# A change to a kernel

A Trainium2 kernel in Tile. Each change is traced through the code before it is run; then its result is given, and at the end why.

## The inputs

The reference program's inputs, by name, type and shape:

~~~text
x: float32 [2, 1024, 256]
cond_1024: float32 [2, 256]
L0_cond_Wx: float32 [256, 1024]
L0_cond_Wh: float32 [256, 1024]
L0_cond_b: float32 [1024]
L1_cond_W_router: float32 [8, 512]
L1_cond_router_bias: float32 [8]
L1_cond_s_w1: float32 [2, 512, 256]
L1_cond_s_w3: float32 [2, 512, 256]
L1_cond_s_w2: float32 [2, 256, 512]
L1_cond_r_w1: float32 [8, 256, 256]
L1_cond_r_w2: float32 [8, 256, 256]
~~~

## The kernel

This version passes the check below.

~~~python
from contextlib import ExitStack
import concourse.bass as bass
import concourse.tile as tile
from concourse import mybir
from concourse.masks import make_identity
from concourse._compat import with_exitstack
F32 = mybir.dt.float32
AF = mybir.ActivationFunctionType
ALU = mybir.AluOpType
AX = mybir.AxisListType
PSUM = bass.MemoryType.PSUM
P = 128
N = 2
T = 1024
D = 256
K = D // P
Q = 4
ROWS = P // Q
TB = ROWS // N
E = 8
HR = 256
NS = 2
HS = 512
TOP_K = 2
TOK = 512
SUB = TOK // P
NBLK = N * T // TOK
NTILE = N * T // P
@with_exitstack
def lstm_moe_kernel(
    ctx: ExitStack,
    tc: tile.TileContext,
    xT: bass.AP,
    condT: bass.AP,
    wx: bass.AP,
    wh: bass.AP,
    b: bass.AP,
    wrT: bass.AP,
    rbias: bass.AP,
    s_w1T: bass.AP,
    s_w3T: bass.AP,
    s_w2T: bass.AP,
    r_w1T: bass.AP,
    r_w2T: bass.AP,
    out: bass.AP,
):
    nc = tc.nc
    const = ctx.enter_context(tc.tile_pool(name="const", bufs=1))
    wx_sb = const.tile([P, K, 4 * D], F32, name="wx_sb")
    wh_sb = const.tile([P, K, 4 * D], F32, name="wh_sb")
    cond_sb = const.tile([P, K, N], F32, name="cond_sb")
    xT_sb = const.tile([P, K, T, N], F32, name="xT_sb")
    b_sb = const.tile([P, 4 * D], F32, name="b_sb")
    one_sb = const.tile([P, ROWS], F32, name="one_sb")
    nc.vector.memset(b_sb, 0.0)
    nc.vector.memset(one_sb, 0.0)
    nc.vector.memset(one_sb[0:1, :], 1.0)
    xT_v = xT.rearrange("(k p) t n -> p k t n", p=P)
    nc.sync.dma_start(out=b_sb[0:1, :], in_=b)
    nc.sync.dma_start(out=cond_sb, in_=condT.rearrange("(k p) n -> p k n", p=P))
    for k in range(K):
        nc.sync.dma_start(out=wx_sb[:, k, :], in_=wx[k * P : (k + 1) * P, :])
        nc.scalar.dma_start(out=wh_sb[:, k, :], in_=wh[k * P : (k + 1) * P, :])
    for q in range(4):
        for k in range(K):
            cols = slice(q * T // 4, (q + 1) * T // 4)
            nc.sync.dma_start(out=xT_sb[:, k, cols, :], in_=xT_v[:, k, cols, :])
    wr_sb = const.tile([P, 2 * K, E], F32, name="wr_sb")
    rb_sb = const.tile([P, E], F32, name="rb_sb")
    w1_sb = const.tile([P, K, NS * HS], F32, name="w1_sb")
    w3_sb = const.tile([P, K, NS * HS], F32, name="w3_sb")
    w2_sb = const.tile([P, NS * HS // P, D], F32, name="w2_sb")
    r1_sb = const.tile([P, K, E * HR], F32, name="r1_sb")
    r2_sb = const.tile([P, E * HR // P, D], F32, name="r2_sb")
    nc.sync.dma_start(out=wr_sb, in_=wrT.rearrange("(k p) e -> p k e", p=P))
    nc.sync.dma_start(out=rb_sb, in_=rbias.to_broadcast([P, E]))
    nc.sync.dma_start(out=w1_sb, in_=s_w1T.rearrange("(k p) f -> p k f", p=P))
    nc.sync.dma_start(out=w3_sb, in_=s_w3T.rearrange("(k p) f -> p k f", p=P))
    nc.sync.dma_start(out=w2_sb, in_=s_w2T.rearrange("(c p) d -> p c d", p=P))
    nc.sync.dma_start(out=r1_sb, in_=r_w1T.rearrange("(k p) f -> p k f", p=P))
    nc.sync.dma_start(out=r2_sb, in_=r_w2T.rearrange("(c p) d -> p c d", p=P))
    ident = const.tile([P, P], F32, name="ident")
    make_identity(nc, ident)
    x2T = const.tile([P, K, N, T], F32, name="x2T")
    with tc.tile_pool(name="gates_ps", bufs=2, space=PSUM) as gates_ps, tc.tile_pool(
        name="step", bufs=3
    ) as stepp:
        SLOT = K * ROWS
        DIAG = SLOT + N
        hs, diags = [], []
        for i in range(2):
            flat = const.tile([P, TB * DIAG], F32, name=f"h{i}")
            nc.gpsimd.memset(flat, 0.0)
            hs.append(
                flat[:, : TB * SLOT].rearrange("p (u k r) -> p u k r", k=K, r=ROWS)
            )
            diags.append(flat.rearrange("p (u s) -> p u s", s=DIAG))
        def h_at(t):
            return hs[t // TB % 2][:, t % TB]
        def h_cols(t):
            u = t % TB
            return h_at(t)[:, :, N * u : N * (u + 1)]
        def project(grp):
            ps = gates_ps.tile([P, 4, K, 32], F32, name="ps")
            for k in range(-1, K):
                for q in range(Q):
                    cols = slice(q * D, (q + 1) * D)
                    nc.tensor.matmul(
                        ps[q * ROWS : (q + 1) * ROWS],
                        one_sb if k < 0 else xT_sb[:, k, grp * TB : (grp + 1) * TB, :],
                        b_sb[:, cols] if k < 0 else wx_sb[:, k, cols],
                        start=(k < 0),
                        stop=False,
                        skip_group_check=True,
                    )
            return ps
        def residual(grp, u0, u1):
            t0 = grp * TB - 1
            for n in range(N):
                h_n = diags[grp % 2][:, u0:u1, n : n + ROWS + 1 : ROWS]
                nc.gpsimd.tensor_add(
                    x2T[:, :, n, t0 + u0 : t0 + u1],
                    xT_sb[:, :, t0 + u0 : t0 + u1, n],
                    h_n.rearrange("p u k -> p k u"),
                )
        nc.vector.tensor_copy(h_cols(0), cond_sb)
        c_prev = stepp.tile([P, K, N], F32, name="c_new")
        nc.vector.memset(c_prev, 0.0)
        nxt = project(0)
        for t in range(T):
            grp, u = divmod(t, TB)
            if u == 0:
                ps = nxt
            for k in range(K):
                for q in range(Q):
                    nc.tensor.matmul(
                        ps[q * ROWS : (q + 1) * ROWS],
                        h_at(t)[:, k, :],
                        wh_sb[:, k, q * D : (q + 1) * D],
                        start=False,
                        stop=(u == TB - 1 and k == K - 1),
                        skip_group_check=True,
                    )
            if u == 0 and t + TB < T:
                nxt = project(grp + 1)
            gT = stepp.tile([P, 4, K, ROWS], F32, name="gT")
            nc.vector.transpose(
                gT.rearrange("p a k r -> p (a k r)"), ps.rearrange("p a k j -> p (a k j)")
            )
            rows = slice(N * u, N * (u + 1))
            sig = stepp.tile([P, 3, K, N], F32, name="sig")
            g = stepp.tile([P, K, N], F32, name="g")
            nc.scalar.activation(sig, gT[:, 0:3, :, rows], AF.Sigmoid)
            nc.scalar.activation(g, gT[:, 3, :, rows], AF.Tanh)
            fc = stepp.tile([P, K, N], F32, name="fc")
            nc.vector.tensor_mul(fc, sig[:, 1], c_prev)
            ig = stepp.tile([P, K, N], F32, name="ig")
            nc.vector.tensor_mul(ig, sig[:, 0], g)
            c_new = stepp.tile([P, K, N], F32, name="c_new")
            nc.vector.tensor_add(c_new, fc, ig)
            tanh_c = stepp.tile([P, K, N], F32, name="tanh_c")
            nc.scalar.activation(tanh_c, c_new, AF.Tanh)
            nc.vector.tensor_mul(h_cols(t + 1), sig[:, 2], tanh_c)
            c_prev = c_new
            if u == TB - 1:
                residual(grp, 1 if grp == 0 else 0, TB)
        residual(T // TB, 0, 1)
    x2 = x2T.rearrange("p k n t -> p k (n t)")
    out_v = out.rearrange("n t d -> (n t) d")
    gate = const.tile([P, NTILE, E], F32, name="gate")
    with tc.tile_pool(name="route", bufs=1) as route, tc.tile_pool(
        name="route_ps", bufs=1, space=PSUM
    ) as route_ps:
        cond_b = route.tile([P, K, N, P], F32, name="cond_b")
        nc.vector.tensor_copy(
            cond_b, cond_sb.unsqueeze(3).to_broadcast([P, K, N, P])
        )
        lg = route_ps.tile([P, NTILE, E], F32, name="lg")
        for i in range(NTILE):
            n = i * P // T
            for k in range(2 * K):
                lhs = x2[:, k, i * P : (i + 1) * P] if k < K else cond_b[:, k - K, n, :]
                nc.tensor.matmul(
                    lg[:, i, :], lhs, wr_sb[:, k, :], start=(k == 0), stop=(k == 2 * K - 1)
                )
        def big(name):
            return route.tile([P, NTILE, E], F32, name=name)
        def small(name):
            return route.tile([P, NTILE], F32, name=name)
        def wide(a):
            return a.unsqueeze(2).to_broadcast([P, NTILE, E])
        rev = route.tile([P, E], F32, name="rev")
        nc.gpsimd.iota(
            rev,
            pattern=[[-1, E]],
            base=E,
            channel_multiplier=0,
            allow_small_or_imprecise_dtypes=True,
        )
        rev_w = rev.unsqueeze(1).to_broadcast([P, NTILE, E])
        s = big("s")
        nc.scalar.activation(s, lg, AF.Sigmoid)
        sel = big("sel")
        nc.vector.tensor_tensor(
            sel, s, rb_sb.unsqueeze(1).to_broadcast([P, NTILE, E]), ALU.add
        )
        hots = []
        for j in range(TOP_K):
            m = small(f"m{j}")
            nc.vector.tensor_reduce(m, sel, AX.X, ALU.max)
            eq = big(f"eq{j}")
            nc.vector.tensor_tensor(eq, sel, wide(m), ALU.is_equal)
            pos = big(f"pos{j}")
            nc.vector.tensor_tensor(pos, eq, rev_w, ALU.mult)
            first = small(f"first{j}")
            nc.vector.tensor_reduce(first, pos, AX.X, ALU.max)
            hot = big(f"hot{j}")
            nc.vector.tensor_tensor(hot, pos, wide(first), ALU.is_equal)
            hots.append(hot)
            if j + 1 < TOP_K:
                left = big(f"left{j}")
                nc.vector.scalar_tensor_tensor(left, hot, -3.0e38, sel, ALU.mult, ALU.add)
                sel = left
        hot = big("hot")
        nc.vector.tensor_add(hot, hots[0], hots[1])
        picked = big("picked")
        nc.vector.tensor_mul(picked, hot, s)
        den = small("den")
        nc.vector.tensor_reduce(den, picked, AX.X, ALU.add)
        ok = small("ok")
        nc.vector.tensor_scalar(ok, den, 1e-9, None, ALU.is_gt)
        den_e = small("den_e")
        nc.vector.tensor_scalar(den_e, den, 1e-9, None, ALU.add)
        rec = small("rec")
        nc.vector.reciprocal(rec, den_e)
        rec_ok = small("rec_ok")
        nc.vector.tensor_mul(rec_ok, rec, ok)
        even = small("even")
        nc.vector.tensor_scalar(even, ok, -1.0 / TOP_K, 1.0 / TOP_K, ALU.mult, ALU.add)
        scaled = big("scaled")
        nc.vector.tensor_tensor(scaled, picked, wide(rec_ok), ALU.mult)
        evened = big("evened")
        nc.vector.tensor_tensor(evened, hot, wide(even), ALU.mult)
        nc.vector.tensor_add(gate, scaled, evened)
    with tc.tile_pool(name="hidden", bufs=2) as hidden, tc.tile_pool(
        name="work", bufs=3
    ) as work, tc.tile_pool(name="up_ps", bufs=4, space=PSUM) as up_ps, tc.tile_pool(
        name="down_ps", bufs=3, space=PSUM
    ) as down_ps:
        for blk in range(NBLK):
            toks = slice(blk * TOK, (blk + 1) * TOK)
            h_s = hidden.tile([P, NS * HS // P, TOK], F32, name="h_s")
            for c in range(NS * HS // P):
                cols = slice(c * P, (c + 1) * P)
                up = up_ps.tile([P, TOK], F32, name="up")
                for k in range(K):
                    nc.tensor.matmul(
                        up, w1_sb[:, k, cols], x2[:, k, toks], start=(k == 0), stop=(k == K - 1)
                    )
                val = up_ps.tile([P, TOK], F32, name="up")
                for k in range(K):
                    nc.tensor.matmul(
                        val, w3_sb[:, k, cols], x2[:, k, toks], start=(k == 0), stop=(k == K - 1)
                    )
                act = work.tile([P, TOK], F32, name="act")
                nc.scalar.activation(act, up, AF.Silu)
                nc.vector.tensor_mul(h_s[:, c, :], act, val)
            h_r = hidden.tile([P, E * HR // P, TOK], F32, name="h_r", bufs=1)
            for c in range(E * HR // P):
                cols = slice(c * P, (c + 1) * P)
                up = up_ps.tile([P, TOK], F32, name="up")
                for k in range(K):
                    nc.tensor.matmul(
                        up, r1_sb[:, k, cols], x2[:, k, toks], start=(k == 0), stop=(k == K - 1)
                    )
                nc.scalar.activation(h_r[:, c, :], up, AF.Gelu)
            for j in range(SUB):
                i = blk * SUB + j
                cols = slice(j * P, (j + 1) * P)
                acc = work.tile([P, D], F32, name="acc")
                ps_s = down_ps.tile([P, D], F32, name="down")
                for c in range(NS * HS // P):
                    nc.tensor.matmul(
                        ps_s, h_s[:, c, cols], w2_sb[:, c, :], start=(c == 0), stop=(c == NS * HS // P - 1)
                    )
                nc.vector.tensor_scalar(acc, ps_s, 1.0 / NS, None, ALU.mult)
                for e in range(E):
                    ps_r = down_ps.tile([P, D], F32, name="down")
                    for h in range(HR // P):
                        c = e * (HR // P) + h
                        nc.tensor.matmul(
                            ps_r, h_r[:, c, cols], r2_sb[:, c, :], start=(h == 0), stop=(h == HR // P - 1)
                        )
                    nc.vector.scalar_tensor_tensor(
                        acc, ps_r, gate[:, i, e : e + 1], acc, ALU.mult, ALU.add
                    )
                ps_x = down_ps.tile([P, D], F32, name="down")
                x_kqj = ps_x.rearrange("p (q k j) -> p k q j", q=Q, k=K)
                for k in range(K):
                    nc.tensor.transpose(
                        x_kqj[:, k], x2[:, k, i * P : (i + 1) * P], ident
                    )
                res = work.tile([P, D], F32, name="res")
                nc.vector.scalar_tensor_tensor(
                    res, acc, 1.0 / (NS + TOP_K), ps_x, ALU.mult, ALU.add
                )
                nc.sync.dma_start(out=out_v[i * P : (i + 1) * P, :], in_=res)
def kernel(
    x,
    cond_1024,
    L0_cond_Wx,
    L0_cond_Wh,
    L0_cond_b,
    L1_cond_W_router,
    L1_cond_router_bias,
    L1_cond_s_w1,
    L1_cond_s_w3,
    L1_cond_s_w2,
    L1_cond_r_w1,
    L1_cond_r_w2,
):
    import numpy as np
    import concourse.bacc as bacc
    from concourse.bass_utils import run_bass_kernel_spmd
    def units(w):
        w = np.asarray(w)
        return w.reshape(Q, K, ROWS, -1).swapaxes(0, 1).reshape(w.shape)
    def gates(w):
        w = np.asarray(w)
        return w.reshape(-1, 4, Q, D // Q).swapaxes(1, 2).reshape(w.shape)
    def up(w):
        return units(np.asarray(w).transpose(2, 0, 1).reshape(D, -1))
    def down(w):
        return np.asarray(w).transpose(0, 2, 1).reshape(-1, D)
    wr = np.asarray(L1_cond_W_router).T
    ins = {
        "xT": units(np.asarray(x).transpose(2, 1, 0)),
        "condT": units(np.asarray(cond_1024).T),
        "wx": gates(units(L0_cond_Wx)),
        "wh": gates(units(L0_cond_Wh)),
        "b": gates(np.asarray(L0_cond_b).reshape(1, -1)),
        "wrT": np.concatenate([units(wr[:D]), units(wr[D:])]),
        "rbias": np.asarray(L1_cond_router_bias).reshape(1, -1),
        "s_w1T": up(L1_cond_s_w1),
        "s_w3T": up(L1_cond_s_w3),
        "s_w2T": down(L1_cond_s_w2),
        "r_w1T": up(L1_cond_r_w1),
        "r_w2T": down(L1_cond_r_w2),
    }
    nc = bacc.Bacc("TRN2", target_bir_lowering=False, num_devices=1)
    arrays, args = {}, []
    for name, a in ins.items():
        a = np.ascontiguousarray(a)
        arrays[f"in_{name}_dram"] = a
        args.append(
            nc.dram_tensor(
                f"in_{name}_dram", a.shape, mybir.dt.from_np(a.dtype), kind="ExternalInput"
            ).ap()
        )
    args.append(nc.dram_tensor("out_dram", (N, T, D), F32, kind="ExternalOutput").ap())
    with tile.TileContext(nc) as tc:
        with tc.manual_schedule():
            lstm_moe_kernel(tc, *args)
    r = run_bass_kernel_spmd(nc, [arrays], core_ids=[0])
    return r.results[0]["out_dram"]
~~~

## The check

Each version is built for the chip and then run in the instruction-level simulator with its race detector on. The run must end, and the outputs must be finite and agree with the reference within bounds. A version can fail by a data race, a semaphore race, a deadlock, NaN or inf, wrong values, a read of memory that it has not written, or a refusal by the build. The simulator fills memory that was never written with NaN and refuses most reads of bytes that still belong to an earlier tile. Tile gives a tile its slot at its first write; tiles of one tag take their slots in the order in which the code first writes them, while other ready work may be reordered; a deadlock over slots is found when the kernel is built. The race detector takes semaphore waits and drains, with what follows from them, as order. Queue order serves between TensorE's matmuls and transposes, except in the row-tile case below; on another engine it does not order a compute instruction's write after an earlier compute instruction's read, whatever the distance. It also counts as data races, when nothing orders them, two engines on one PSUM bank and 32-partition quadrant, reads included; two matmuls from different row tiles of one tiling mode into one bank and quadrant; and two Pool instructions in which different Q7 cores both read or both write the same 16 partitions, the cores being counted from each operand's start partition. A wait on an engine's compute instruction covers its earlier compute instructions. Most reads of SBUF or PSUM bytes last written under another tensor's name are refused, padding included.

## Change 1, to the kernel above

~~~diff
--- before.py
+++ after.py
@@ -1,3 +1,4 @@
+from collections import deque
 from contextlib import ExitStack
 import concourse.bass as bass
 import concourse.tile as tile
@@ -5,6 +6,7 @@
 from concourse.masks import make_identity
 from concourse._compat import with_exitstack
 F32 = mybir.dt.float32
+BF16 = mybir.dt.bfloat16
 AF = mybir.ActivationFunctionType
 ALU = mybir.AluOpType
 AX = mybir.AxisListType
@@ -22,10 +24,28 @@
 NS = 2
 HS = 512
 TOP_K = 2
-TOK = 512
-SUB = TOK // P
-NBLK = N * T // TOK
-NTILE = N * T // P
+GROUPS = [128] * 7 + [64] * 2
+KEEP_BUSY = 0
+OUT_SCALE = 1.0 / (NS + TOP_K)
+RSQRT2 = 0.7071067811865476
+class Fill:
+    def __init__(self):
+        self.pe, self.act, self.dve = deque(), deque(), deque()
+        self.step = 0
+    def add(self, queue, cost, fn, lag):
+        queue.append((self.step + lag, cost, fn))
+    def to_act(self, cost, fn, lag=0):
+        self.add(self.act, cost, fn, lag)
+    def to_dve(self, cost, fn, lag=1):
+        self.add(self.dve, cost, fn, lag)
+    def run(self, queue, budget):
+        while queue and queue[0][0] <= self.step and queue[0][1] <= budget:
+            _, cost, fn = queue.popleft()
+            budget -= cost
+            fn()
+    def run_pe(self, count):
+        for _ in range(min(count, len(self.pe))):
+            self.pe.popleft()()
 @with_exitstack
 def lstm_moe_kernel(
     ctx: ExitStack,
@@ -79,232 +99,330 @@
     nc.sync.dma_start(out=w2_sb, in_=s_w2T.rearrange("(c p) d -> p c d", p=P))
     nc.sync.dma_start(out=r1_sb, in_=r_w1T.rearrange("(k p) f -> p k f", p=P))
     nc.sync.dma_start(out=r2_sb, in_=r_w2T.rearrange("(c p) d -> p c d", p=P))
+    SHARED = OUT_SCALE / NS
     ident = const.tile([P, P], F32, name="ident")
     make_identity(nc, ident)
-    x2T = const.tile([P, K, N, T], F32, name="x2T")
-    with tc.tile_pool(name="gates_ps", bufs=2, space=PSUM) as gates_ps, tc.tile_pool(
-        name="step", bufs=3
-    ) as stepp:
-        SLOT = K * ROWS
-        DIAG = SLOT + N
-        hs, diags = [], []
-        for i in range(2):
-            flat = const.tile([P, TB * DIAG], F32, name=f"h{i}")
-            nc.gpsimd.memset(flat, 0.0)
-            hs.append(
-                flat[:, : TB * SLOT].rearrange("p (u k r) -> p u k r", k=K, r=ROWS)
-            )
-            diags.append(flat.rearrange("p (u s) -> p u s", s=DIAG))
-        def h_at(t):
-            return hs[t // TB % 2][:, t % TB]
-        def h_cols(t):
-            u = t % TB
-            return h_at(t)[:, :, N * u : N * (u + 1)]
-        def project(grp):
-            ps = gates_ps.tile([P, 4, K, 32], F32, name="ps")
-            for k in range(-1, K):
-                for q in range(Q):
-                    cols = slice(q * D, (q + 1) * D)
-                    nc.tensor.matmul(
-                        ps[q * ROWS : (q + 1) * ROWS],
-                        one_sb if k < 0 else xT_sb[:, k, grp * TB : (grp + 1) * TB, :],
-                        b_sb[:, cols] if k < 0 else wx_sb[:, k, cols],
-                        start=(k < 0),
-                        stop=False,
-                        skip_group_check=True,
-                    )
-            return ps
-        def residual(grp, u0, u1):
-            t0 = grp * TB - 1
-            for n in range(N):
-                h_n = diags[grp % 2][:, u0:u1, n : n + ROWS + 1 : ROWS]
-                nc.gpsimd.tensor_add(
-                    x2T[:, :, n, t0 + u0 : t0 + u1],
-                    xT_sb[:, :, t0 + u0 : t0 + u1, n],
-                    h_n.rearrange("p u k -> p k u"),
+    ident_s = const.tile([P, P], F32, name="ident_s")
+    nc.vector.tensor_scalar(ident_s, ident, 1.0 / SHARED, None, ALU.mult)
+    rev = const.tile([P, E], F32, name="rev")
+    nc.gpsimd.iota(
+        rev,
+        pattern=[[-1, E]],
+        base=E,
+        channel_multiplier=0,
+        allow_small_or_imprecise_dtypes=True,
+    )
+    x2T = const.tile([P, K, T, N], F32, name="x2T")
+    gates_ps = ctx.enter_context(tc.tile_pool(name="gates_ps", bufs=2, space=PSUM))
+    fill_ps = ctx.enter_context(tc.tile_pool(name="fill_ps", bufs=4, space=PSUM))
+    lg_ps = ctx.enter_context(tc.tile_pool(name="lg_ps", bufs=1, space=PSUM))
+    stepp = ctx.enter_context(tc.tile_pool(name="step", bufs=3))
+    hidden = ctx.enter_context(tc.tile_pool(name="hidden", bufs=1))
+    work = ctx.enter_context(tc.tile_pool(name="work", bufs=3))
+    route = ctx.enter_context(tc.tile_pool(name="route", bufs=2))
+    fill = Fill()
+    if KEEP_BUSY:
+        busy_ps = ctx.enter_context(tc.tile_pool(name="busy_ps", bufs=1, space=PSUM))
+        busy_w = const.tile([P, P], BF16, name="busy_w")
+        busy_x = const.tile([P, 512], BF16, name="busy_x")
+        nc.vector.memset(busy_w, 1.0)
+        nc.vector.memset(busy_x, 1.0)
+        busy = busy_ps.tile([P, 512], F32, name="busy")
+    cond_lg = const.tile([P, E], F32, name="cond_lg")
+    x2 = x2T.rearrange("p k t n -> p k (t n)")
+    out_tn = out.rearrange("n t d -> t n d")
+    def condition_scores():
+        cond_b = const.tile([P, K, P // N, N], F32, name="cond_b")
+        nc.vector.tensor_copy(
+            cond_b, cond_sb.unsqueeze(2).to_broadcast([P, K, P // N, N])
+        )
+        lg = lg_ps.tile([P, 2, E], F32, name="lg")
+        for k in range(K):
+            nc.tensor.matmul(
+                lg[:, 0, :], cond_b[:, k].rearrange("p s n -> p (s n)"), wr_sb[:, K + k, :],
+                start=(k == 0), stop=(k == K - 1),
+            )
+        nc.vector.tensor_copy(cond_lg, lg[:, 0, :])
+    def experts(t0, S):
+        W = N * S
+        NT = W // P
+        mov = [x2[:, k, N * t0 : N * t0 + W] for k in range(K)]
+        st = {}
+        def lhs(k, i):
+            return toks(mov[k], i)
+        def toks(a, i):
+            return a[:, i * P : (i + 1) * P]
+        def scores(i):
+            if i == 0:
+                st["lg"] = lg_ps.tile([P, 2, E], F32, name="lg")
+            for k in range(K):
+                nc.tensor.matmul(
+                    st["lg"][:, i, :], lhs(k, i), wr_sb[:, k, :],
+                    start=(k == 0), stop=(k == K - 1),
                 )
-        nc.vector.tensor_copy(h_cols(0), cond_sb)
-        c_prev = stepp.tile([P, K, N], F32, name="c_new")
-        nc.vector.memset(c_prev, 0.0)
-        nxt = project(0)
-        for t in range(T):
-            grp, u = divmod(t, TB)
-            if u == 0:
-                ps = nxt
-            for k in range(K):
-                for q in range(Q):
-                    nc.tensor.matmul(
-                        ps[q * ROWS : (q + 1) * ROWS],
-                        h_at(t)[:, k, :],
-                        wh_sb[:, k, q * D : (q + 1) * D],
-                        start=False,
-                        stop=(u == TB - 1 and k == K - 1),
-                        skip_group_check=True,
-                    )
-            if u == 0 and t + TB < T:
-                nxt = project(grp + 1)
-            gT = stepp.tile([P, 4, K, ROWS], F32, name="gT")
-            nc.vector.transpose(
-                gT.rearrange("p a k r -> p (a k r)"), ps.rearrange("p a k j -> p (a k j)")
-            )
-            rows = slice(N * u, N * (u + 1))
-            sig = stepp.tile([P, 3, K, N], F32, name="sig")
-            g = stepp.tile([P, K, N], F32, name="g")
-            nc.scalar.activation(sig, gT[:, 0:3, :, rows], AF.Sigmoid)
-            nc.scalar.activation(g, gT[:, 3, :, rows], AF.Tanh)
-            fc = stepp.tile([P, K, N], F32, name="fc")
-            nc.vector.tensor_mul(fc, sig[:, 1], c_prev)
-            ig = stepp.tile([P, K, N], F32, name="ig")
-            nc.vector.tensor_mul(ig, sig[:, 0], g)
-            c_new = stepp.tile([P, K, N], F32, name="c_new")
-            nc.vector.tensor_add(c_new, fc, ig)
-            tanh_c = stepp.tile([P, K, N], F32, name="tanh_c")
-            nc.scalar.activation(tanh_c, c_new, AF.Tanh)
-            nc.vector.tensor_mul(h_cols(t + 1), sig[:, 2], tanh_c)
-            c_prev = c_new
-            if u == TB - 1:
-                residual(grp, 1 if grp == 0 else 0, TB)
-        residual(T // TB, 0, 1)
-    x2 = x2T.rearrange("p k n t -> p k (n t)")
-    out_v = out.rearrange("n t d -> (n t) d")
-    gate = const.tile([P, NTILE, E], F32, name="gate")
-    with tc.tile_pool(name="route", bufs=1) as route, tc.tile_pool(
-        name="route_ps", bufs=1, space=PSUM
-    ) as route_ps:
-        cond_b = route.tile([P, K, N, P], F32, name="cond_b")
-        nc.vector.tensor_copy(
-            cond_b, cond_sb.unsqueeze(3).to_broadcast([P, K, N, P])
-        )
-        lg = route_ps.tile([P, NTILE, E], F32, name="lg")
-        for i in range(NTILE):
-            n = i * P // T
-            for k in range(2 * K):
-                lhs = x2[:, k, i * P : (i + 1) * P] if k < K else cond_b[:, k - K, n, :]
-                nc.tensor.matmul(
-                    lg[:, i, :], lhs, wr_sb[:, k, :], start=(k == 0), stop=(k == 2 * K - 1)
-                )
+            if i == NT - 1:
+                fill.to_dve(0.2, add_condition)
         def big(name):
-            return route.tile([P, NTILE, E], F32, name=name)
+            return route.tile([P, NT, E], F32, name=name)
         def small(name):
-            return route.tile([P, NTILE], F32, name=name)
+            return route.tile([P, NT], F32, name=name)
         def wide(a):
-            return a.unsqueeze(2).to_broadcast([P, NTILE, E])
-        rev = route.tile([P, E], F32, name="rev")
-        nc.gpsimd.iota(
-            rev,
-            pattern=[[-1, E]],
-            base=E,
-            channel_multiplier=0,
-            allow_small_or_imprecise_dtypes=True,
-        )
-        rev_w = rev.unsqueeze(1).to_broadcast([P, NTILE, E])
-        s = big("s")
-        nc.scalar.activation(s, lg, AF.Sigmoid)
-        sel = big("sel")
-        nc.vector.tensor_tensor(
-            sel, s, rb_sb.unsqueeze(1).to_broadcast([P, NTILE, E]), ALU.add
-        )
-        hots = []
-        for j in range(TOP_K):
-            m = small(f"m{j}")
-            nc.vector.tensor_reduce(m, sel, AX.X, ALU.max)
-            eq = big(f"eq{j}")
-            nc.vector.tensor_tensor(eq, sel, wide(m), ALU.is_equal)
-            pos = big(f"pos{j}")
-            nc.vector.tensor_tensor(pos, eq, rev_w, ALU.mult)
-            first = small(f"first{j}")
-            nc.vector.tensor_reduce(first, pos, AX.X, ALU.max)
-            hot = big(f"hot{j}")
-            nc.vector.tensor_tensor(hot, pos, wide(first), ALU.is_equal)
-            hots.append(hot)
-            if j + 1 < TOP_K:
-                left = big(f"left{j}")
-                nc.vector.scalar_tensor_tensor(left, hot, -3.0e38, sel, ALU.mult, ALU.add)
-                sel = left
-        hot = big("hot")
-        nc.vector.tensor_add(hot, hots[0], hots[1])
-        picked = big("picked")
-        nc.vector.tensor_mul(picked, hot, s)
-        den = small("den")
-        nc.vector.tensor_reduce(den, picked, AX.X, ALU.add)
-        ok = small("ok")
-        nc.vector.tensor_scalar(ok, den, 1e-9, None, ALU.is_gt)
-        den_e = small("den_e")
-        nc.vector.tensor_scalar(den_e, den, 1e-9, None, ALU.add)
-        rec = small("rec")
-        nc.vector.reciprocal(rec, den_e)
-        rec_ok = small("rec_ok")
-        nc.vector.tensor_mul(rec_ok, rec, ok)
-        even = small("even")
-        nc.vector.tensor_scalar(even, ok, -1.0 / TOP_K, 1.0 / TOP_K, ALU.mult, ALU.add)
-        scaled = big("scaled")
-        nc.vector.tensor_tensor(scaled, picked, wide(rec_ok), ALU.mult)
-        evened = big("evened")
-        nc.vector.tensor_tensor(evened, hot, wide(even), ALU.mult)
-        nc.vector.tensor_add(gate, scaled, evened)
-    with tc.tile_pool(name="hidden", bufs=2) as hidden, tc.tile_pool(
-        name="work", bufs=3
-    ) as work, tc.tile_pool(name="up_ps", bufs=4, space=PSUM) as up_ps, tc.tile_pool(
-        name="down_ps", bufs=3, space=PSUM
-    ) as down_ps:
-        for blk in range(NBLK):
-            toks = slice(blk * TOK, (blk + 1) * TOK)
-            h_s = hidden.tile([P, NS * HS // P, TOK], F32, name="h_s")
-            for c in range(NS * HS // P):
-                cols = slice(c * P, (c + 1) * P)
-                up = up_ps.tile([P, TOK], F32, name="up")
+            return a.unsqueeze(2).to_broadcast([P, NT, E])
+        def add_condition():
+            st["z"] = big("z")
+            nc.vector.tensor_add(
+                st["z"], st["lg"][:, :NT, :], cond_lg.unsqueeze(1).to_broadcast([P, NT, E])
+            )
+            fill.to_act(0.25, squash, lag=1)
+        def squash():
+            st["s"] = big("s")
+            nc.scalar.activation(st["s"], st["z"], AF.Sigmoid)
+            for fn in choose():
+                fill.to_dve(0.18, fn)
+        def choose():
+            s = st["s"]
+            rev_w = rev.unsqueeze(1).to_broadcast([P, NT, E])
+            ops = []
+            sel0 = big("sel")
+            ops.append(lambda: nc.vector.tensor_tensor(
+                sel0, s, rb_sb.unsqueeze(1).to_broadcast([P, NT, E]), ALU.add))
+            sel = sel0
+            hots = []
+            for j in range(TOP_K):
+                m, eq, pos = small(f"m{j}"), big(f"eq{j}"), big(f"pos{j}")
+                first, hot = small(f"first{j}"), big(f"hot{j}")
+                ops.append(lambda m=m, sel=sel: nc.vector.tensor_reduce(m, sel, AX.X, ALU.max))
+                ops.append(lambda eq=eq, sel=sel, m=m: nc.vector.tensor_tensor(
+                    eq, sel, wide(m), ALU.is_equal))
+                ops.append(lambda pos=pos, eq=eq: nc.vector.tensor_tensor(pos, eq, rev_w, ALU.mult))
+                ops.append(lambda first=first, pos=pos: nc.vector.tensor_reduce(
+                    first, pos, AX.X, ALU.max))
+                ops.append(lambda hot=hot, pos=pos, first=first: nc.vector.tensor_tensor(
+                    hot, pos, wide(first), ALU.is_equal))
+                hots.append(hot)
+                if j + 1 < TOP_K:
+                    left = big(f"left{j}")
+                    ops.append(lambda left=left, hot=hot, sel=sel: nc.vector.scalar_tensor_tensor(
+                        left, hot, -3.0e38, sel, ALU.mult, ALU.add))
+                    sel = left
+            hot, picked = big("hot"), big("picked")
+            den, ok, den_e, rec = small("den"), small("ok"), small("den_e"), small("rec")
+            rec_ok, even = small("rec_ok"), small("even")
+            scaled, evened, gate = big("scaled"), big("evened"), big("gate")
+            st["gate"] = gate
+            g = OUT_SCALE / 2
+            ops += [
+                lambda: nc.vector.tensor_add(hot, hots[0], hots[1]),
+                lambda: nc.vector.tensor_mul(picked, hot, s),
+                lambda: nc.vector.tensor_reduce(den, picked, AX.X, ALU.add),
+                lambda: nc.vector.tensor_scalar(ok, den, 1e-9, None, ALU.is_gt),
+                lambda: nc.vector.tensor_scalar(den_e, den, 1e-9, None, ALU.add),
+                lambda: nc.vector.reciprocal(rec, den_e),
+                lambda: nc.vector.scalar_tensor_tensor(rec_ok, rec, g, ok, ALU.mult, ALU.mult),
+                lambda: nc.vector.tensor_scalar(
+                    even, ok, -g / TOP_K, g / TOP_K, ALU.mult, ALU.add),
+                lambda: nc.vector.tensor_tensor(scaled, picked, wide(rec_ok), ALU.mult),
+                lambda: nc.vector.tensor_tensor(evened, hot, wide(even), ALU.mult),
+                lambda: nc.vector.tensor_add(gate, scaled, evened),
+            ]
+            return ops
+        def up_product(ps, half, w, c, k):
+            nc.tensor.matmul(
+                ps[:, half, :W], w[:, k, c * P : (c + 1) * P], mov[k],
+                start=(k == 0), stop=(k == K - 1), skip_group_check=True,
+            )
+        def shared_up(c, i):
+            if i == 0:
+                if c == 0:
+                    st["h_s"] = hidden.tile([P, NS * HS // P, N * P], F32, name="h_s")
+                st["up"] = fill_ps.tile([P, 2, 256], F32, name="ps_f")
+            up_product(st["up"], i // K, w3_sb if i // K else w1_sb, c, i % K)
+            if i == 2 * K - 1:
+                ps = st["up"]
+                fill.to_act(0.4, lambda: shared_act(c, ps))
+        def shared_act(c, ps):
+            sg = work.tile([P, N * P], F32, name="sg")
+            nc.scalar.activation(sg[:, :W], ps[:, 0, :W], AF.Sigmoid)
+            y = work.tile([P, N * P], F32, name="y")
+            fill.to_dve(0.4, lambda: nc.vector.tensor_mul(y[:, :W], ps[:, 0, :W], sg[:, :W]))
+            fill.to_dve(0.4, lambda: nc.vector.tensor_mul(
+                st["h_s"][:, c, :W], ps[:, 1, :W], y[:, :W]))
+        def routed_up(c2, i):
+            if i == 0:
+                if c2 == 0:
+                    st["h_r"] = hidden.tile([P, E * HR // P, N * P], F32, name="h_r")
+                st["up"] = fill_ps.tile([P, 2, 256], F32, name="ps_f")
+            up_product(st["up"], i // K, r1_sb, 2 * c2 + i // K, i % K)
+            if i == 2 * K - 1:
+                ps = st["up"]
+                fill.to_act(0.65, lambda: routed_act(c2, ps))
+        def routed_act(c2, ps):
+            er = work.tile([P, 2, N * P], F32, name="er")
+            nc.scalar.activation(er[:, :, :W], ps[:, :, :W], AF.Erf, scale=RSQRT2)
+            fill.to_dve(0.7, lambda: nc.vector.scalar_tensor_tensor(
+                st["h_r"][:, 2 * c2 : 2 * c2 + 2, :W], er[:, :, :W], 1.0, ps[:, :, :W],
+                ALU.add, ALU.mult))
+        def shared_down(i, c):
+            if c < 0:
+                st["down"] = fill_ps.tile([P, 2, 256], F32, name="ps_f")
+                x_kqj = st["down"][:, 0, :].rearrange("p (q k j) -> p k q j", q=Q, k=K)
                 for k in range(K):
                     nc.tensor.matmul(
-                        up, w1_sb[:, k, cols], x2[:, k, toks], start=(k == 0), stop=(k == K - 1)
+                        x_kqj[:, k], lhs(k, i), ident_s,
+                        start=(k == 0), stop=False, skip_group_check=True,
                     )
-                val = up_ps.tile([P, TOK], F32, name="up")
-                for k in range(K):
-                    nc.tensor.matmul(
-                        val, w3_sb[:, k, cols], x2[:, k, toks], start=(k == 0), stop=(k == K - 1)
-                    )
-                act = work.tile([P, TOK], F32, name="act")
-                nc.scalar.activation(act, up, AF.Silu)
-                nc.vector.tensor_mul(h_s[:, c, :], act, val)
-            h_r = hidden.tile([P, E * HR // P, TOK], F32, name="h_r", bufs=1)
-            for c in range(E * HR // P):
-                cols = slice(c * P, (c + 1) * P)
-                up = up_ps.tile([P, TOK], F32, name="up")
-                for k in range(K):
-                    nc.tensor.matmul(
-                        up, r1_sb[:, k, cols], x2[:, k, toks], start=(k == 0), stop=(k == K - 1)
-                    )
-                nc.scalar.activation(h_r[:, c, :], up, AF.Gelu)
-            for j in range(SUB):
-                i = blk * SUB + j
-                cols = slice(j * P, (j + 1) * P)
-                acc = work.tile([P, D], F32, name="acc")
-                ps_s = down_ps.tile([P, D], F32, name="down")
-                for c in range(NS * HS // P):
-                    nc.tensor.matmul(
-                        ps_s, h_s[:, c, cols], w2_sb[:, c, :], start=(c == 0), stop=(c == NS * HS // P - 1)
-                    )
-                nc.vector.tensor_scalar(acc, ps_s, 1.0 / NS, None, ALU.mult)
-                for e in range(E):
-                    ps_r = down_ps.tile([P, D], F32, name="down")
-                    for h in range(HR // P):
-                        c = e * (HR // P) + h
-                        nc.tensor.matmul(
-                            ps_r, h_r[:, c, cols], r2_sb[:, c, :], start=(h == 0), stop=(h == HR // P - 1)
-                        )
-                    nc.vector.scalar_tensor_tensor(
-                        acc, ps_r, gate[:, i, e : e + 1], acc, ALU.mult, ALU.add
-                    )
-                ps_x = down_ps.tile([P, D], F32, name="down")
-                x_kqj = ps_x.rearrange("p (q k j) -> p k q j", q=Q, k=K)
-                for k in range(K):
-                    nc.tensor.transpose(
-                        x_kqj[:, k], x2[:, k, i * P : (i + 1) * P], ident
-                    )
-                res = work.tile([P, D], F32, name="res")
-                nc.vector.scalar_tensor_tensor(
-                    res, acc, 1.0 / (NS + TOP_K), ps_x, ALU.mult, ALU.add
+                return
+            last = c == NS * HS // P - 1
+            nc.tensor.matmul(
+                st["down"][:, 0, :], toks(st["h_s"][:, c, :], i), w2_sb[:, c, :],
+                start=False, stop=last, skip_group_check=True,
+            )
+            if last:
+                ps = st["down"]
+                fill.to_dve(0.45, lambda: begin_sum(i, ps))
+        def begin_sum(i, ps):
+            st["acc", i] = work.tile([P, D], F32, name="acc")
+            nc.vector.tensor_scalar(st["acc", i], ps[:, 0, :], SHARED, None, ALU.mult)
+        def routed_down(i, e2, j):
+            if j == 0:
+                st["down"] = fill_ps.tile([P, 2, 256], F32, name="ps_f")
+            ps, half, h = st["down"], j // (HR // P), j % (HR // P)
+            c = (2 * e2 + half) * (HR // P) + h
+            nc.tensor.matmul(
+                ps[:, half, :], toks(st["h_r"][:, c, :], i), r2_sb[:, c, :],
+                start=(h == 0), stop=(h == HR // P - 1), skip_group_check=True,
+            )
+            if j == 2 * (HR // P) - 1:
+                for half in range(2):
+                    fill.to_dve(0.5, lambda half=half: add_expert(i, 2 * e2 + half, ps[:, half, :]))
+        def add_expert(i, e, ps):
+            acc = st["acc", i]
+            nc.vector.scalar_tensor_tensor(
+                acc, ps, st["gate"][:, i, e : e + 1], acc, ALU.mult, ALU.add
+            )
+            if e == E - 1:
+                t = t0 + i * (P // N)
+                nc.sync.dma_start(out=out_tn[t : t + P // N], in_=acc)
+        units = [lambda i=i: scores(i) for i in range(NT)]
+        for c in range(NS * HS // P):
+            units += [lambda c=c, i=i: shared_up(c, i) for i in range(2 * K)]
+        for c2 in range(E * HR // P // 2):
+            units += [lambda c2=c2, i=i: routed_up(c2, i) for i in range(2 * K)]
+        for i in range(NT):
+            units += [lambda i=i, c=c: shared_down(i, c) for c in range(-1, NS * HS // P)]
+            for e2 in range(E // 2):
+                units += [
+                    lambda i=i, e2=e2, j=j: routed_down(i, e2, j)
+                    for j in range(2 * (HR // P))
+                ]
+        fill.pe.extend(units)
+    SLOT = K * ROWS
+    DIAG = SLOT + N
+    hs, diags = [], []
+    for i in range(2):
+        flat = const.tile([P, TB * DIAG], F32, name=f"h{i}")
+        nc.gpsimd.memset(flat, 0.0)
+        hs.append(flat[:, : TB * SLOT].rearrange("p (u k r) -> p u k r", k=K, r=ROWS))
+        diags.append(flat.rearrange("p (u s) -> p u s", s=DIAG)[:, :, :SLOT])
+    def h_at(t):
+        return hs[t // TB % 2][:, t % TB]
+    def h_cols(t):
+        u = t % TB
+        return h_at(t)[:, :, N * u : N * (u + 1)]
+    def project(ps, grp, k):
+        for q in range(Q):
+            cols = slice(q * D, (q + 1) * D)
+            nc.tensor.matmul(
+                ps[q * ROWS : (q + 1) * ROWS],
+                one_sb if k < 0 else xT_sb[:, k, grp * TB : (grp + 1) * TB, :],
+                b_sb[:, cols] if k < 0 else wx_sb[:, k, cols],
+                start=(k < 0),
+                stop=False,
+                skip_group_check=True,
+            )
+    def gates_tile():
+        return gates_ps.tile([P, 4, K, 32], F32, name="ps")
+    def residual(grp, u0, u1):
+        t0 = grp * TB - 1
+        nc.gpsimd.tensor_add(
+            x2T[:, :, t0 + u0 : t0 + u1, :],
+            xT_sb[:, :, t0 + u0 : t0 + u1, :],
+            diags[grp % 2][:, u0:u1].rearrange("p u (k r) -> p k u r", r=ROWS)[:, :, :, :N],
+        )
+    ends, e0 = {}, 0
+    for S in GROUPS:
+        ends[e0 + S - 1] = (e0, S)
+        e0 += S
+    assert e0 == T
+    nc.vector.tensor_copy(h_cols(0), cond_sb)
+    c_prev = stepp.tile([P, K, N], F32, name="c_new")
+    nc.vector.memset(c_prev, 0.0)
+    nxt = gates_tile()
+    for k in range(-1, K):
+        project(nxt, 0, k)
+    condition_scores()
+    due = 0
+    for t in range(T):
+        fill.step = t
+        grp, u = divmod(t, TB)
+        if u == 0:
+            ps = nxt
+        for k in range(K):
+            for q in range(Q):
+                nc.tensor.matmul(
+                    ps[q * ROWS : (q + 1) * ROWS],
+                    h_at(t)[:, k, :],
+                    wh_sb[:, k, q * D : (q + 1) * D],
+                    start=False,
+                    stop=(u == TB - 1 and k == K - 1),
+                    skip_group_check=True,
                 )
-                nc.sync.dma_start(out=out_v[i * P : (i + 1) * P, :], in_=res)
+        if t + TB < T:
+            if u == 1:
+                nxt = gates_tile()
+            if u in (1, 6, 11):
+                project(nxt, grp + 1, u // 5 - 1)
+        for _ in range(KEEP_BUSY):
+            nc.tensor.matmul(busy, busy_w, busy_x, start=True, stop=True, skip_group_check=True)
+        left = max(1, due - t)
+        fill.run_pe(-(-len(fill.pe) // left))
+        gT = stepp.tile([P, 4, K, ROWS], F32, name="gT")
+        nc.vector.transpose(
+            gT.rearrange("p a k r -> p (a k r)"), ps.rearrange("p a k j -> p (a k j)")
+        )
+        rows = slice(N * u, N * (u + 1))
+        sig = stepp.tile([P, 3, K, N], F32, name="sig")
+        g = stepp.tile([P, K, N], F32, name="g")
+        nc.scalar.activation(sig, gT[:, 0:3, :, rows], AF.Sigmoid)
+        nc.scalar.activation(g, gT[:, 3, :, rows], AF.Tanh)
+        fc = stepp.tile([P, K, N], F32, name="fc")
+        nc.vector.tensor_mul(fc, sig[:, 1], c_prev)
+        ig = stepp.tile([P, K, N], F32, name="ig")
+        nc.vector.tensor_mul(ig, sig[:, 0], g)
+        c_new = stepp.tile([P, K, N], F32, name="c_new")
+        nc.vector.tensor_add(c_new, fc, ig)
+        tanh_c = stepp.tile([P, K, N], F32, name="tanh_c")
+        nc.scalar.activation(tanh_c, c_new, AF.Tanh)
+        fill.run(fill.act, 1.4)
+        nc.vector.tensor_mul(h_cols(t + 1), sig[:, 2], tanh_c)
+        c_prev = c_new
+        if u == TB - 1:
+            residual(grp, int(grp == 0 or t - TB in ends), TB)
+        if t in ends:
+            residual(grp + 1, 0, 1)
+            if t == T - 1:
+                drain(fill)
+            t0, S = ends[t]
+            experts(t0, S)
+            due = t + S
+        fill.run(fill.dve, 0.9)
+    drain(fill)
+def drain(fill):
+    while fill.pe or fill.act or fill.dve:
+        fill.step += 1
+        fill.run_pe(4)
+        fill.run(fill.act, 100.0)
+        fill.run(fill.dve, 100.0)
 def kernel(
     x,
     cond_1024,
~~~

### Trace

1. Hunks in order.
 - Constants: `GROUPS = [128]*7 + [64]*2`, `KEEP_BUSY = 0`, and a `Fill` class with PE, ACT and DVE queues.
 - Setup: `ident_s`, `rev`, and `x2T` re-laid as [P,K,T,N]. PSUM pools are gates 2, fill 4, lg 1.
 - `condition_scores` writes `cond_lg`.
 - `experts` holds scores, gating, up and down products in `ps_f` tiles, with `h_s`/`h_r` at bufs=1.
 - `project` is split over u=1, 6, 11; `residual` is one Pool add.
 - The step loop runs queued work under budgets, and `drain` empties it.

2. Space. PSUM: `ps` is 1 KiB padded to a bank, `[P, 2, 256]` is exactly 2 KiB, so 2+4+1 = 7 of 8 banks. `KEEP_BUSY` is 0, so `busy_ps` is never made. SBUF per partition: weights, xT, x2T and state come to about 117 KiB, hidden 8+16, work 3×(1+1+2+1)=15, the rest a few KiB. That is near 160 of about 208.

3. Is the diagonal view right? `h_at(u)` column N·u+n of half k lies at 64u+32k+2u+n. `diags` gives 66u+32k+n, the same address. At grp 0, u=15 the add covers slots 1..15 into x2T times 0..14. At t=31, slots 0..15 go to times 15..30. At t=127, `residual(8,0,1)` writes time 127; at t=143, `t - TB` = 127 is in `ends`, so slot 0 is skipped. The last call is `residual(64,0,1)`, time 1023. All times are covered. All operands start at partition 0, so each Q7 core keeps its own 16 partitions.

4. Gate projection: `gates_tile` is first written at u=1. The other bank's last reader was the transpose at the preceding u=15, earlier on DVE. The k=-1 matmul starts each quadrant at u=1, with wx k=0,1 at u=6,11, all before the bank is used. The column tiles write four separate quadrants.

5. Are the accumulation bits safe in `ps_f`? Half 0 finishes both k before half 1's `start=(k == 0)` clears the bank's bits; data stays, as the Trainium skill's PSUM page states. In `shared_down`, k=0 clears the bank and writes its strided columns; k=1 without start finds clear bits on its own columns and overwrites; the w2 products then find every bit set and add. The lg columns are finished one tile at a time, likewise.

6. Arithmetic. `ident_s` is 1/SHARED and `begin_sum` multiplies by SHARED, leaving x2 plus shared·OUT_SCALE/2. `(erf + 1)*x` is twice gelu and g is OUT_SCALE/2. Silu is up·sigmoid. `even` becomes (g/2)(1-ok). Column order q,k,j undoes `units`. Token order is (t n), matching `out_tn` and `cond_b`. The DMA pairs [64,2,256] with [128,256], equal in element count and order; no printed line refuses that.

7. First writers: `cond_lg` is copied before any group; `add_condition` reads only `:NT`. `gate` is written by choose ops, queued long before `add_expert` in the same FIFO. Only `:W` of sg, y, er and the hidden tiles is read. `acc` comes from `begin_sum` ahead of the adds. ACT reads each `ps_f` before DVE does, through sg or er, so the two engines do not share the bank at once.

8. Can PE outrun the four `ps_f` slots? A 128-group has 2+32+32+50 = 116 units over 127 steps, one per step: a tile per four steps, which DVE keeps up with. At t=959, 52 units remain and 90 are added, with due 1023. At 960, ceil(142/63)=3; three per step holds through 975, then 94/47=2 through 1022.

9. By hand: the first shared-down tile starts at 960, the routed tiles at 963, 965, 966, 967. `add_expert` costs 0.5 under budget 0.9, so one runs per step: 965 to 972 for i=0. The second shared-down tile starts at 969 with two routed tiles live; `begin_sum` is at 973, and the second set of adds runs 974 to 981. Starts at 972, 973, 974, 976 see at most three live tiles.

10. Next group: score at 978, shared tiles S0 at 978, S1 980, S2 982, S3 984, S4 986, S5 988. At 981 the last add leaves 0.4, so `add_condition` (0.2) also runs; squash is at 982, ahead of S1's activation. Its 23 choose ops thus precede S1's multiplies. S0's two run at 982. Does 0.9 admit five ops of 0.18? In doubles, in units of 2^-55: 32425917317067572 less 6485183463413514 four times, with rounding, leaves 6485183463413516, enough for the fifth. So 5 per step at 983 to 986 and 3 at 987, leaving 0.36, below 0.4. S1's two multiplies run at 988.

11. S5's first write, also at step 988, needs S1's slot. On PE it follows the gate matmuls of 988 and the end of S4. On DVE S1's release follows the transpose and `h_cols` of 988, which need those gate matmuls and `tanh_c`. S4's sg on ACT needs S1's sg slot, freed by the y multiply, but comes after `tanh_c`. No edge returns to the blocked matmul, so there is no cycle. S2 goes at 989, S3 at 990, so S6 at 990 is clear. The margin is zero steps: one more choose step would close a cycle.

12. Routed tiles then take two steps each against 0.7, and routed-down two steps against two adds. PE empties at 1022. `drain` gives PE four units per step and DVE 100.0, so at most about three tiles are live. bufs=1 `h_s` and `h_r` are rewritten only after the previous group's down products, earlier on PE.

13. Forecast: no race or value fault found. The riskiest access is S5's first write at step 988, closed by `fill.run(fill.dve, 0.9)` of the same step, which needs only PE work ahead of that write. A pass is expected, with a slot deadlock as the residual risk.

Verdict before the run: it passes the check (chance of passing: 71 in 100).

### Result

The version passed the check. It also gave the right result on a Trainium2 chip.

## Why change 1 passed

A near version read memory that it had not written, or went out of bounds:

~~~text
RuntimeError: Attempt to read data for sbuf tensor x2T_106 (id: 22) accessed memory that's partially uninitialized
~~~

From that version to this one:

~~~diff
--- before.py
+++ after.py
@@ -408,11 +408,10 @@
         c_prev = c_new
         if u == TB - 1:
-            residual(grp, 1 if grp == 0 else 0, TB)
-            if t == T - 1:
-                residual(T // TB, 0, 1)
-        if t - 1 in ends or t == T - 1:
+            residual(grp, int(grp == 0 or t - TB in ends), TB)
+        if t in ends:
+            residual(grp + 1, 0, 1)
             if t == T - 1:
                 drain(fill)
-            t0, S = ends[t if t == T - 1 else t - 1]
+            t0, S = ends[t]
             experts(t0, S)
             due = t + S
~~~

The place most easily broken is `x2T` at a group's last time. That time's hidden state is `h_cols(t + 1)`, slot 0 of the next block, so the block's own `residual` would add it only 16 steps later. For the first group, `experts(0, 128)` is queued at t=127. `scores(0)` runs at step 128, and `scores(1)` at step 129 reads times 64..127. `residual(grp + 1, 0, 1)` at t=127 is `residual(8, 0, 1)`, which writes time 127 before those reads are issued. Tile orders the Pool write before the TensorE read. `int(grp == 0 or t - TB in ends)` then starts the call at t=143 at slot 1, so times 128..142 follow and nothing is missed.

The near version queued `experts` when `t - 1 in ends`, at t=128, so `scores(1)` came at step 130. Its only write of time 127 was `residual(8, 0, 16)` at t=143. The message's `x2T` "partially uninitialized" fits that; the reader is likely `scores(1)`, since the message names no instruction. Deciding rule, from the message and the check: memory must be written before it is read, and delaying the reader by one step does not write it. The code fixes the times.

The trace in hindsight. The forecast was right. Step 3 decided it: "At t=127, `residual(8,0,1)` writes time 127". It did not set that beside the first read, `scores(1)` at step 129, and step 7's list of first writers leaves `x2T` out, so the closing is incomplete. No step's conclusion is found false, but step 7's "ACT reads each `ps_f` before DVE does" is too wide: it holds for the up tiles, while the down tiles are read by DVE alone. Recounted: 23 choose operations, 116 and 90 units, 52 left at t=959, S5 starting at 988 with S1's multiplies in the same step. The result settles the doubts on the slot cycle at 988 and on the output DMA shape, in simulator and on chip. Step 11's "one more choose step would close a cycle" is not run and assumes strict engine order from the builder.

To carry over. When work is moved inside a producing loop, compare the step that writes each group's last element with the step of its first read; here that element lay in the next block's slot 0 and needed its own early write.
